# Edge-feature logit pipeline: feature loads moved to the ACT queue and the transpose/dot groups split around the flag and the slot sort

A Trainium2 kernel in raw Bass, reviewed for correctness before it was run.

## The reference

~~~python
import numpy as np
import jax
import jax.numpy as jnp
def _softmax(x, axis=-1):
    return jax.nn.softmax(x, axis=axis)
def _gelu(x):
    return jax.nn.gelu(x, approximate=True)
def _silu(x):
    return jax.nn.silu(x)
def _sigmoid(x):
    return jax.nn.sigmoid(x)
def _layernorm(x, axis=-1, eps=1e-05):
    m = jnp.mean(x, axis=axis, keepdims=True)
    v = jnp.var(x, axis=axis, keepdims=True)
    return (x - m) / jnp.sqrt(v + eps)
def _scatter_add(tgt, idx, src, axis=0):
    return tgt.at[idx].add(src)
def _segment_sum(src, seg, n):
    return jax.ops.segment_sum(src, seg, n)
kernel_name = 'mk_gnn_preln_d4_gnn_r32_b36eef'
def setup_inputs(seed: int=0):
    np.random.seed(seed)
    _w = jnp.asarray
    def _rec_inputs():
        import jax
        import jax.numpy as jnp
        _gk = jax.random.key(seed)
        x = -0.000202 + 1 * jax.random.normal(jax.random.fold_in(_gk, 1), (3125, 64), jnp.float32)
        _s = jax.random.randint(jax.random.fold_in(_gk, 2), (25000,), 0, 3125, jnp.int32)
        _d = jax.random.randint(jax.random.fold_in(_gk, 3), (25000,), 0, 3125, jnp.int32)
        _loop = jnp.arange(3125, dtype=jnp.int32)
        src = jnp.concatenate([_s, _d, _loop])
        dst = jnp.concatenate([_d, _s, _loop])
        _o = jnp.argsort(dst, stable=True)
        src = src[_o]
        dst = dst[_o]
        edge_attr_64 = 9.41057e-06 + 1 * jax.random.normal(jax.random.fold_in(_gk, 12), (53125, 64), jnp.float32)
        edge_weight = jax.random.uniform(jax.random.fold_in(_gk, 13), (53125,), jnp.float32, 0.0, 1)
        node_vec1 = jax.random.uniform(jax.random.fold_in(_gk, 14), (3125, 1), jnp.float32, 0.0, 0.999993)
        node_vec1_n2 = jax.random.uniform(jax.random.fold_in(_gk, 15), (3125, 1), jnp.float32, 0.0, 0.999993)
        return (x, src, dst, edge_attr_64, edge_weight, node_vec1, node_vec1_n2)
    x, src, dst, edge_attr_64, edge_weight, node_vec1, node_vec1_n2 = _rec_inputs()
    def _L0_gnn_setup():
        import jax, jax.numpy as jnp
        import numpy as np
        K = 10
        ALPHA = 0.1
        N_NODES = 3125
        N_EDGES = 31250
        D_FEAT = 64
        key = jax.random.key(seed)
        k1, k2, k3 = jax.random.split(key, 3)
        feat = jax.random.normal(k1, (N_NODES, D_FEAT), dtype=jnp.float32)
        edge_src = jax.random.randint(k2, (N_EDGES,), 0, N_NODES, dtype=jnp.int32)
        edge_dst = jax.random.randint(k3, (N_EDGES,), 0, N_NODES, dtype=jnp.int32)
        return {'feat': feat, 'edge_src': edge_src, 'edge_dst': edge_dst}
    _L0_gnn_all = _L0_gnn_setup()
    _L0_gnn_in = {k: v for k, v in _L0_gnn_all.items() if k in ()}
    del _L0_gnn_all
    def _L1_gnn_setup():
        import jax, jax.numpy as jnp
        import numpy as np
        N_NODES = 50000
        N_EDGES = 25000
        EMB = 64
        HEADS = 4
        key = jax.random.key(seed)
        k1, k2, k3, k4, k5, k6 = jax.random.split(key, 6)
        scale = 1.0 / np.sqrt(EMB)
        return {'embeds': jax.random.normal(k1, (N_NODES, EMB), dtype=jnp.float32), 'rows': jax.random.randint(k2, (N_EDGES,), 0, N_NODES, dtype=jnp.int64), 'cols': jax.random.randint(k3, (N_EDGES,), 0, N_NODES, dtype=jnp.int64), 'qTrans': jax.random.normal(k4, (EMB, EMB), dtype=jnp.float32) * scale, 'kTrans': jax.random.normal(k5, (EMB, EMB), dtype=jnp.float32) * scale, 'vTrans': jax.random.normal(k6, (EMB, EMB), dtype=jnp.float32) * scale}
    _L1_gnn_all = _L1_gnn_setup()
    _L1_gnn_in = {k: v for k, v in _L1_gnn_all.items() if k in ('qTrans', 'kTrans', 'vTrans')}
    del _L1_gnn_all
    def _L2_gnn_setup():
        import jax, jax.numpy as jnp
        import numpy as np
        N_NODES = 50000
        N_EDGES = 25000
        D_IN = 64
        D_OUT = 64
        key = jax.random.key(seed)
        ks = jax.random.split(key, 8)
        feat = jax.random.normal(ks[0], (N_NODES, D_IN), dtype=jnp.float32)
        weight = jax.random.uniform(ks[1], (N_EDGES,), dtype=jnp.float32)
        W_self = jax.random.normal(ks[2], (D_OUT, D_IN), dtype=jnp.float32) * 0.1
        b_self = jax.random.normal(ks[3], (D_OUT,), dtype=jnp.float32) * 0.1
        W_neigh = jax.random.normal(ks[4], (D_OUT, D_IN), dtype=jnp.float32) * 0.1
        b_neigh = jax.random.normal(ks[5], (D_OUT,), dtype=jnp.float32) * 0.1
        src = jax.random.randint(ks[6], (N_EDGES,), 0, N_NODES, dtype=jnp.int64)
        dst = jax.random.randint(ks[7], (N_EDGES,), 0, N_NODES, dtype=jnp.int64)
        return {'feat': feat, 'weight': weight, 'W_self': W_self, 'b_self': b_self, 'W_neigh': W_neigh, 'b_neigh': b_neigh, 'src': src, 'dst': dst}
    _L2_gnn_all = _L2_gnn_setup()
    _L2_gnn_in = {k: v for k, v in _L2_gnn_all.items() if k in ('W_self', 'b_self', 'W_neigh', 'b_neigh')}
    del _L2_gnn_all
    def _L3_gnn_setup():
        import jax, jax.numpy as jnp
        import numpy as np
        N = 3125
        E = 100000
        D = 64
        key = jax.random.key(seed)
        k = jax.random.split(key, 7)
        weight = jax.random.normal(k[0], (N, D), dtype=jnp.float32) * 0.05
        ps_w = jax.random.normal(k[1], (1, D), dtype=jnp.float32) * 0.1
        review_feat = jax.random.normal(k[2], (E, D), dtype=jnp.float32)
        cj = jax.random.uniform(k[3], (N, 1), dtype=jnp.float32)
        ci = jax.random.uniform(k[4], (N, 1), dtype=jnp.float32)
        src = jax.random.randint(k[5], (E,), 0, N, dtype=jnp.int32)
        dst = jax.random.randint(k[6], (E,), 0, N, dtype=jnp.int32)
        return {'weight': weight, 'ps_w': ps_w, 'review_feat': review_feat, 'cj': cj, 'ci': ci, 'src': src, 'dst': dst}
    _L3_gnn_all = _L3_gnn_setup()
    _L3_gnn_in = {k: v for k, v in _L3_gnn_all.items() if k in ('ps_w',)}
    del _L3_gnn_all
    return {'x': x, 'src': src, 'dst': dst, 'edge_attr_64': edge_attr_64, 'edge_weight': edge_weight, 'node_vec1': node_vec1, 'node_vec1_n2': node_vec1_n2, 'L1_gnn_qTrans': _L1_gnn_in['qTrans'], 'L1_gnn_kTrans': _L1_gnn_in['kTrans'], 'L1_gnn_vTrans': _L1_gnn_in['vTrans'], 'L2_gnn_W_self': _L2_gnn_in['W_self'], 'L2_gnn_b_self': _L2_gnn_in['b_self'], 'L2_gnn_W_neigh': _L2_gnn_in['W_neigh'], 'L2_gnn_b_neigh': _L2_gnn_in['b_neigh'], 'L3_gnn_ps_w': _L3_gnn_in['ps_w']}
def reference(x, src, dst, edge_attr_64, edge_weight, node_vec1, node_vec1_n2, L1_gnn_qTrans, L1_gnn_kTrans, L1_gnn_vTrans, L2_gnn_W_self, L2_gnn_b_self, L2_gnn_W_neigh, L2_gnn_b_neigh, L3_gnn_ps_w):
    import jax
    import jax.numpy as jnp
    def _L0_gnn_ref(feat, edge_src, edge_dst):
        import jax, jax.numpy as jnp
        import numpy as np
        K = 10
        ALPHA = 0.1
        N_NODES = 3125
        N_EDGES = 31250
        D_FEAT = 64
        n = feat.shape[0]
        deg = jax.ops.segment_sum(jnp.ones_like(edge_dst, dtype=feat.dtype), edge_dst, num_segments=n)
        norm = jnp.power(jnp.clip(deg, 1.0, None), -0.5)[:, None]
        feat_0 = feat
        h = feat
        for _ in range(K):
            msg = h[edge_src] * norm[edge_src]
            agg = jax.ops.segment_sum(msg, edge_dst, num_segments=n)
            h = (1.0 - ALPHA) * (agg * norm) + ALPHA * feat_0
        return h
    def _L1_gnn_ref(embeds, rows, cols, qTrans, kTrans, vTrans):
        import jax, jax.numpy as jnp
        import numpy as np
        N_NODES = 50000
        N_EDGES = 25000
        EMB = 64
        HEADS = 4
        n_nodes = embeds.shape[0]
        head_dim = EMB // HEADS
        rowEmb = embeds[rows]
        colEmb = embeds[cols]
        q = (rowEmb @ qTrans).reshape(-1, HEADS, head_dim)
        k = (colEmb @ kTrans).reshape(-1, HEADS, head_dim)
        v = (colEmb @ vTrans).reshape(-1, HEADS, head_dim)
        att = jnp.einsum('ehd,ehd->eh', q, k)
        att = jnp.clip(att, -10.0, 10.0)
        expAtt = jnp.exp(att)
        attNorm = jax.ops.segment_sum(expAtt, rows, num_segments=n_nodes)[rows]
        att = expAtt / (attNorm + 1e-08)
        res = (att[:, :, None] * v).reshape(-1, EMB)
        out = jax.ops.segment_sum(res, rows, num_segments=n_nodes)
        return out
    def _L2_gnn_ref(feat, weight, W_self, b_self, W_neigh, b_neigh, src, dst):
        import jax, jax.numpy as jnp
        import numpy as np
        N_NODES = 50000
        N_EDGES = 25000
        D_IN = 64
        D_OUT = 64
        n = feat.shape[0]
        msg = feat[src] * weight[:, None]
        neigh_sum = jax.ops.segment_sum(msg, dst, num_segments=n)
        deg = jax.ops.segment_sum(jnp.ones_like(weight), dst, num_segments=n)
        h_neigh = neigh_sum / jnp.maximum(deg, 1.0)[:, None]
        rst = feat @ W_self.T + b_self + (h_neigh @ W_neigh.T + b_neigh)
        return rst
    def _L3_gnn_ref(weight, ps_w, review_feat, cj, ci, src, dst):
        import jax, jax.numpy as jnp
        import numpy as np
        N = 3125
        E = 100000
        D = 64
        feat = weight * cj
        pa = jax.nn.sigmoid(review_feat @ ps_w.T)
        msg = pa * feat[src]
        h = jax.ops.segment_sum(msg, dst, num_segments=weight.shape[0])
        return h * ci
    h = jnp.maximum(_layernorm(x, axis=-1), 0.0)
    x = x + _L0_gnn_ref(h, src, dst)
    h = jnp.maximum(_layernorm(x, axis=-1), 0.0)
    x = x + _L1_gnn_ref(h, src, dst, L1_gnn_qTrans, L1_gnn_kTrans, L1_gnn_vTrans)
    h = jnp.maximum(_layernorm(x, axis=-1), 0.0)
    x = x + _L2_gnn_ref(h, edge_weight, L2_gnn_W_self, L2_gnn_b_self, L2_gnn_W_neigh, L2_gnn_b_neigh, src, dst)
    h = jnp.maximum(_layernorm(x, axis=-1), 0.0)
    x = x + _L3_gnn_ref(h, L3_gnn_ps_w, edge_attr_64, node_vec1, node_vec1_n2, src, dst)
    return x
_drawn_inputs = setup_inputs
def setup_inputs(seed=0):
    import zlib
    import numpy as np
    out = dict(_drawn_inputs(seed))
    spreads = {}
    factors = {'edge_weight': 2.773}
    for name, (base, spread) in spreads.items():
        noise = np.random.default_rng([zlib.crc32(name.encode()), seed]).standard_normal(out[name].shape)
        drawn = base * np.exp(spread * noise) if base else spread * noise
        out[name] = jnp.asarray(drawn.astype(out[name].dtype))
    for name, factor in factors.items():
        out[name] = (out[name] * factor).astype(out[name].dtype)
    return out
~~~

## The kernel before

This version passed the check below.

Parts that the change does not touch are left out, as marked.

~~~python
import concourse.bass as bass
from concourse import mybir
from contextlib import ExitStack
F32, F16, BF16, I32 = mybir.dt.float32, mybir.dt.float16, mybir.dt.bfloat16, mybir.dt.int32
SIZE = {F32: 4, I32: 4, F16: 2, BF16: 2}
ALU, ACT, AX = mybir.AluOpType, mybir.ActivationFunctionType, mybir.AxisListType
N, E, D = 3125, 53125, 64
P = 125
T = N // P
J = E // P
HEADS, HD = 4, D // 4
M1 = D + HEADS
TB = 7
NBANK = -(-T // TB)
K0, ALPHA, EPS = 10, 0.1, 1e-5
CJ = 25
ROUND = 12582912.0
L = 128
C = T + 1
Q = T * C
QT = -(-Q // L)
GSCALE = 4096.0
CH = 4
NCH = -(-T // CH)
JT = J // T
JP = JT + 1
BT = 5
W2 = 2 * C
JH = 9
TA = 14
AG = [4] * 6 + [2]
KG = [14, 12]
SU = 5
OW = L
CP = C // 2
def graph_net(nc, x, src, dst, edge_attr, edge_weight, cj, ci,
              wq, wk, wv, w_self, b_self, w_neigh, b_neigh, ps_w, out):
    ctx = ExitStack()
    with ctx:
        def sb(name, shape, dt=F32):
            return ctx.enter_context(nc.sbuf_tensor(name, shape, dt))
        def sem(name):
            return ctx.enter_context(nc.semaphore(name))
        g_table = nc.dram_tensor("g_table", [N, D], F32).ap()
        kv_table = nc.dram_tensor("kv_table", [N, 2 * D], F32).ap()
        slot_rows = nc.dram_tensor("slot_rows", [3, Q * L], BF16).ap()
        w_table = nc.dram_tensor("w_table", [L * Q, 2], F32).ap()
        edge_place = nc.dram_tensor("edge_place", [E, 3], F32).ap()
# ... lines 49 to 52 left out
        base = base_room[0:P, 0:T * D].rearrange("p (t f) -> p t f", t=T)
        hl_room = sb("hl_room", [L, 2 * KG[0] * OW])
        part_room = sb("part_room", [L, 2 * Q])
        part = part_room[:, 0:2 * CH * P].rearrange("p (a n) -> p a n", a=2)
# ... lines 57 to 59 left out
        slot_i = sb("slot_i", [P, J], I32)
        wpa = sb("wpa", [P, J, 2])
        mean = sb("mean", [P, T])
        var = sb("var", [P, T])
# ... lines 64 to 91 left out
        class Carver:
            def __init__(self, at=0):
                self.at = at
            def __call__(self, shape, dt=F32):
# ... lines 96 to 104 left out
                v = v[:, 0:n]
                if len(shape) == 3:
                    v = v.rearrange("p (a b) -> p a b", a=shape[1])
                if len(shape) == 4:
                    v = v.rearrange("p (a b c) -> p a b c", a=shape[1], b=shape[2])
                return v
        adj = arena[0:P, :].bitcast(F16)[:, 0:T * N].rearrange("p (s d) -> p s d", s=T)
        hl = hl_room[:, 0:2 * T * D].bitcast(F16).rearrange("p (a t f) -> p a t f", a=2, t=T)
        rowbc = hl_room[0:P, 0:C * L].bitcast(BF16).rearrange("p (e n) -> p e n", e=2)
        rowT = part_room[:, 0:3 * QT * L // 2].bitcast(BF16).rearrange("p (e c r) -> p e c r", e=3, c=QT)
        wsl = part_room[:, :].rearrange("p (q c) -> p q c", c=2)
        adj_oh = [[hl_room[:, (2 * g + e) * KG[0] * OW // 2:(2 * g + e) * KG[0] * OW // 2 + n * OW // 2].bitcast(BF16)
                   .rearrange("p (a r b) -> p a r b", a=n // 2, b=2) for e in range(2)] for g, n in enumerate(KG)]
        ea_in = hl_room[0:P, 0:2 * CJ * D].rearrange("p (b x) -> p b x", b=2)
        eaT = part_room[:, 0:2 * 4 * P].rearrange("p (b n) -> p b n", b=2)
        cv = Carver()
        src_i, dst_i = cv([P, J], I32), cv([P, J], I32)
# ... lines 122 to 161 left out
        g_dstf, g_w, g_pa, g_z = cv([P, J]), cv([P, J]), cv([P, J]), cv([P, J])
        ea = cv([P, 2, CJ * D])
        node_i, node_f = cv([P, N], I32), cv([P, N])
        hit = cv([P, N])
        idx_s, idx_d = cv([P, 1], I32), cv([P, 1], I32)
        rows, rows_q = cv([P, 2 * D]), cv([P, D])
        qk, att, att2, msg = cv([P, D]), cv([P, HEADS]), cv([P, HEADS]), cv([P, M1])
        zeros = cv([P, 512])
        cv = Carver(arena.shape[1] - T * 3 * M1 - T * 3 * D - 8)
        edge_end = cv.at
        sums = cv([P, T, 3 * M1])
        parts = cv([P, T, 2, 3 * D], F16)
        cv = Carver()
        G1 = cv([L, 2, C, 3 * D])
        G1m = [cv([L, C, M1]), h_room[:, :].rearrange("p (c f) -> p c f", c=C)]
        logit = cv([L, C, HEADS])
        msg1 = cv([L, 2, C, 3 * M1], BF16)
        prod = base_room[:, :].rearrange("p (c f) -> p c f", c=C)
        ohT = cv([P, 2, 2, C * L], BF16)
        ohd_words = cv([L, 2, CP * OW * 2], BF16)
        ohd = [ohd_words[:, g].rearrange("p (a r b) -> p a r b", a=CP, b=2) for g in range(2)]
        assert cv.at <= edge_end
        cv = Carver()
        msgf = cv([L, 2, C, D])
        msg2 = cv([L, 2, C, 2 * D], F16)
        assert cv.at <= 2 * C * 3 * D
        def pairs(lanes, n):
            return lanes.rearrange("p (a b) -> p a b", b=2).unsqueeze(2).to_broadcast([L, n // 2, OW, 2])
        def nodes(n):
            return rep2[:, :, :].unsqueeze(1).to_broadcast([L, n // 2, OW, 2])
        ps = ctx.enter_context(nc.psum_tensor("ps", [L, 8, 512], F32))
        acc = ps[:, 2:2 + NBANK, :]
        EA_BLOCKS = -(-CJ * D // L)
        EA_GROUPS = [(c, a, min(4, EA_BLOCKS - a)) for c in range(J // CJ) for a in range(0, EA_BLOCKS, 4)]
        EA_EARLY = 16
        class Sems(dict):
            def __missing__(self, name):
                self[name] = sem(name)
                return self[name]
        S = Sems()
        block = ctx.enter_context(nc.Block())
        PASSES = ["deg"] + ["l0"] * K0 + ["l1", "l2", "l3"]
        WIDTH = {"deg": 1, "l0": D, "l1": M1, "l2": D, "l3": D}
        GROUPS = {"l1": [2] * (C // 2), "l2": [7, 6, 6, 7], "l3": [7, 6, 6, 7]}
        RING = 6
        BANKS = [0, 1, 6, 7]
        PLAN = [(stage, owners[(a // per) % len(owners)], a, min(per, n - a))
                for stage, n, per, owners in (("l1_h", T, 4, "va"), ("l1_qkv", T, 2, "va"), ("l2_cat", T, 4, "va"),
                                              ("l2_w", 1, 1, "v"), ("l2_out", T, 8, "v"))
                for a in range(0, n, per)]
        def turn(g):
            return sum(p[1] == PLAN[g][1] for p in PLAN[:g + 1])
        def fill(stage, emit):
            for g, (name, owner, first, n) in enumerate(PLAN):
                if name == stage:
                    if g >= len(BANKS):
                        nc.tensor.wait_ge(S["taken_" + PLAN[g - len(BANKS)][1]], turn(g - len(BANKS)))
                    for k in range(n):
                        last = emit(first + k, k, n, BANKS[g % len(BANKS)])
                    last.then_inc(S["bank_full"], 1)
        def take(eng, me, stage, copy):
            for g, (name, owner, first, n) in enumerate(PLAN):
                if name == stage and owner == me:
                    eng.wait_ge(S["bank_full"], g + 1)
                    copy(first, n, BANKS[g % len(BANKS)]).then_inc(S["taken_" + me], 1)
        def all_taken(eng, stage):
            for g, (name, owner, first, n) in enumerate(PLAN):
                if name == stage and not any(p[0:2] == (stage, owner) for p in PLAN[g + 1:]):
                    eng.wait_ge(S["taken_" + owner], turn(g))
        def path(eng):
            eng.wait_ge(S["flag_ready"], 1)
            return eng.value_load(flag[0:1, 0:1], min_val=0, max_val=1)
        LAST = 4
        ROOMS = {"l1": 1, "l2": 2, "l3": 2}
# ... lines 236 to 243 left out
            with eng.Fori(0, (T - start) // 2) as i:
                for u in range(2):
                    body(i * 2 + (start + u), (start + u) % 2, range(last + 1))
            for s in range(T, T + last):
                body(s, s % 2, [k for k in range(last + 1) if s - k < T])
        @block.sync
        def _(sp):
            sp.dma_start(src_i, src.rearrange("(p j) -> p j", p=P)).then_inc(S["idx_in"], 16)
            sp.dma_start(dst_i, dst.rearrange("(p j) -> p j", p=P)).then_inc(S["idx_in"], 16)
            sp.dma_start(xs[:, :, :], x.rearrange("(t p) f -> p t f", p=P)).then_inc(S["x_in"], 16)
            sp.dma_start(edge_w, edge_weight.rearrange("(p j) -> p j", p=P)).then_inc(S["edge_in"], 16)
            with nc.allow_non_contiguous_dma("node vectors of one column"):
                sp.dma_start(cjs[:, :], cj.rearrange("(t p) o -> p (t o)", p=P)).then_inc(S["par_in"], 16)
                sp.dma_start(cis[:, :], ci.rearrange("(t p) o -> p (t o)", p=P)).then_inc(S["par_in"], 16)
            sp.dma_start(wqkv[:, 0:D], wq).then_inc(S["par_in"], 16)
            sp.dma_start(wqkv[:, D:2 * D], wk).then_inc(S["par_in"], 16)
            sp.dma_start(wqkv[:, 2 * D:], wv).then_inc(S["par_in"], 16)
            sp.dma_start(w2raw[:, 0:D], w_self).then_inc(S["par_in"], 16)
            sp.dma_start(w2raw[:, D:], w_neigh).then_inc(S["par_in"], 16)
            sp.dma_start(bias2[:, 0:D], b_self.rearrange("(o f) -> o f", o=1)).then_inc(S["par_in"], 16)
            sp.dma_start(bias2[:, D:], b_neigh.rearrange("(o f) -> o f", o=1)).then_inc(S["par_in"], 16)
            sp.dma_start(psw[:, :], ps_w.rearrange("o f -> (o f)").partition_broadcast(P)).then_inc(S["par_in"], 16)
            sp.wait_ge(S["psw2_clear"], 1)
            with nc.allow_non_contiguous_dma("two columns of the edge projection"):
                for e in range(2):
                    sp.dma_start(psw2[e * D:(e + 1) * D, e:e + 1], ps_w.rearrange("o f -> f o")).then_inc(S["psw2_in"], 16)
            sp.wait_ge(S["blank_ready"], 1)
            sp.dma_start(w_table.rearrange("(r q) c -> r (q c)", r=L), blank).then_inc(S["w_cleared"], 16)
            ea_v = edge_attr.rearrange("(p j) f -> p (j f)", p=P)
            for c in range(J // CJ):
                if c >= 2:
                    sp.wait_ge(S["ea_used"], c - 1)
                sp.dma_start(hl_room[0:P, (c % 2) * CJ * D:(c % 2 + 1) * CJ * D], ea_v[:, c * CJ * D:(c + 1) * CJ * D]
                             ).then_inc(S[f"ea_in{c % 2}"], 16)
            way = path(sp)
            def load_rows(p, tables):
                free = ROOMS[p]
                sp.sem_inc(S[p + "_ohT"], free)
                if p == "l1":
                    sp.sem_inc(S["l1_first"], 1)
                def body(d, par, on):
                    if 0 in on:
                        for e, tab in enumerate(tables):
                            room = e if p == "l1" else par
                            sp.wait_ge(S["l1_first" if p == "l1" and e == 0 else p + "_ohT"], d + 1)
                            sp.dma_start(rowbc[:, room], slot_rows[tab, bass.ds(d * (C * L), C * L)].partition_broadcast(P)
                                         ).then_inc(S[p + f"_row{room}"], 16)
                tile_steps(sp, body)
                sp.wait_ge(S[p + "_ohT"], T + free)
            with sp.If(way < 1):
                sp.wait_ge(S["rowT_ready"], 6)
                for e in range(3):
                    full = Q // L
                    sp.dma_start(slot_rows[e, 0:full * L * L].rearrange("(c q r) -> q c r", q=L, r=L),
                                 rowT[:, e, 0:full, :]).then_inc(S["rows_out"], 16)
                    sp.dma_start(slot_rows[e, full * L * L:Q * L].rearrange("(q r) -> q r", r=L),
                                 rowT[0:Q - full * L, e, full, :]).then_inc(S["rows_out"], 16)
            with sp.Else():
                sp.dma_start(g_src, src.rearrange("(p j) -> p j", p=P)).then_inc(S["g_in"], 16)
                sp.dma_start(g_dst, dst.rearrange("(p j) -> p j", p=P)).then_inc(S["g_in"], 16)
                sp.dma_start(g_w, edge_weight.rearrange("(p j) -> p j", p=P)).then_inc(S["g_in"], 16)
                for c in range(J // CJ):
                    if c >= 2:
                        sp.wait_ge(S["g_ea_used"], c - 1)
                    sp.dma_start(ea[:, c % 2], ea_v[:, c * CJ * D:(c + 1) * CJ * D]).then_inc(S[f"g_ea_in{c % 2}"], 16)
                for n in range(K0):
                    sp.wait_ge(S["table_ready"], n + 1)
# ... lines 311 to 335 left out
        def _(pool):
# ... lines 337 to 369 left out
            with pool.If(way < 1):
                pool.wait_ge(S["pa_ready"], 1)
                pool.wait_ge(S["w_cleared"], 16)
                for g in range(J // SU):
                    if g >= 2:
                        pool.wait_ge(S[f"w_out{g % 2}"], g // 2 * (16 * SU))
                    for u in range(g * SU, (g + 1) * SU):
                        pool.indirect_dma_start(w_table, bass.IndirectOffsetOnAxis(slot_i[:, u:u + 1], 0), wpa[:, u], None
                                                ).then_inc(S[f"w_out{g % 2}"], 16)
                pool.wait_ge(S["w_out0"], 16 * SU * (J // SU // 2 + 1))
# ... lines 380 to 391 left out
        def _(act):
# ... lines 393 to 395 left out
            def edge_layer(p):
                groups = GROUPS[p]
                ng = len(groups)
                m1 = 3 * M1 if p == "l1" else 2 * D
                if p == "l1":
# ... lines 401 to 404 left out
                def body(s, par, on):
                    def rows(a, b):
                        for m in range(a, b):
# ... lines 408 to 410 left out
                            act.activation(G1[:, 1 - par, 2 * m:2 * m + 2, :],
                                           ps[:, m % RING, 0:2 * 3 * D].rearrange("p (c f) -> p c f", c=2),
                                           ACT.Copy).then_inc(S["l1_rows"], 1)
                    if p == "l1":
                        if 1 in on:
                            rows(0, RING)
                        if 3 in on:
                            act.wait_ge(S["l1_left"], s - 2)
                            act.activation(msg1[:, 1 - par, :, M1:2 * M1], G1m[1 - par], ACT.Copy).then_inc(S["l1_mid"], 1)
                        if 2 in on:
                            act.wait_ge(S["l1_logit"], s - 1)
                            act.wait_ge(S["l1_low"], s - 1)
                            act.activation(G1m[par][:, :, D:M1], logit, ACT.Exp).then_inc(S["l1_exp"], 1)
                        if 1 in on:
                            rows(RING, ng)
                        if 2 in on:
                            act.wait_ge(S["l1_val"], s + 1)
                            act.wait_ge(S["l1_scat"], s - 1)
                            act.activation(msg1[:, par, :, 0:M1], G1m[par], ACT.Copy).then_inc(S["l1_high"], 1)
                    elif 2 in on:
                        act.wait_ge(S[p + "_low"], s - 1)
                        act.wait_ge(S[p + "_gath"], (s - 2) * ng + 3 * ng)
                        for k in range(groups[-1]):
                            c = C - groups[-1] + k
                            last = act.activation(msgf[:, par, c, :], ps[:, ng - 1, k * D:(k + 1) * D], ACT.Copy,
                                                  scale=wsl[:, bass.ds((s - 2) * C + c, 1), 0 if p == "l2" else 1])
                        last.then_inc(S[p + "_last_rows"], 1)
                        act.wait_ge(S[p + "_last_rows"], s)
                        act.wait_ge(S[p + "_rows"], (s - 1) * (ng - 1) + (ng - 1))
                        act.wait_ge(S[p + "_scat"], s - 1)
                        act.activation(msg2[:, par, :, 0:D], msgf[:, par], ACT.Copy).then_inc(S[p + "_high"], 1)
                    if 4 in on:
                        act.wait_ge(S[p + "_scat"], s - 1)
                        act.activation(sums[:, bass.ds(s - 4, 1), 0:m1], ps[0:P, RING + par, 0:m1].unsqueeze(1),
                                       ACT.Copy).then_inc(S[p + "_sums"], 1)
                tile_steps(act, body)
            for g, (c, first, n) in enumerate(EA_GROUPS):
                act.wait_ge(S["ea_T"], g + 1)
                if g >= 2:
                    act.wait_ge(S["ea_dot"], g - 1)
                act.activation(eaT[:, g % 2, 0:n * P], ps[:, 5 + g % 2, 0:n * P], ACT.Copy).then_inc(S["ea_turned"], 1)
            act.wait_ge(S["ea_dot"], len(EA_GROUPS))
            act.activation(wpa[:, :, 1], ps[0:P, 7, 0:J], ACT.Sigmoid).then_inc(S["pa_ready"], 1)
            way = path(act)
            with act.If(way < 1):
                act.dma_start(edge_place.rearrange("(p j) c -> p (j c)", p=P), place.rearrange("p j c -> p (j c)")
                              ).then_inc(S["place_out"], 16)
                act.activation(rep2[:, :, :], iota_h[:, 0:OW].unsqueeze(2).to_broadcast([L, OW, 2]), ACT.Copy).then_inc(S["rep_ready"], 1)
                act.wait_ge(S["place_out"], 16)
                act.dma_start(placed, edge_place.rearrange("(b r p) c -> r b (p c)", r=BT * JT, p=P)).then_inc(S["place_back"], 16)
            std_of_var(1)
            with act.If(way < 1):
                for e in range(3):
                    for hlf in range(2):
                        act.wait_ge(S["rowT_ps"], 2 * e + hlf + 1)
                        n = min(4, QT - 4 * hlf)
                        for c in range(4 * hlf, 4 * hlf + n):
                            k = min(L, Q - c * L)
                            last = act.activation(rowT[0:k, e, c, :], ps[0:k, 2 + 2 * e + hlf, (c % 4) * L:(c % 4 + 1) * L], ACT.Copy)
                        last.then_inc(S["rowT_ready"], 1)
                act.sem_inc(S["adj_taken"], 6)
                with act.Fori(0, T) as d:
                    for g in range(6):
                        act.wait_ge(S["adj_mm"], d * 7 + (g + 8))
                        act.activation(adj[:, 4 * g:4 * g + 4, bass.ds(d * P, P)],
                                       ps[0:P, g, 0:4 * P].rearrange("p (s d) -> p s d", s=4), ACT.Copy).then_inc(S["adj_taken"], 1)
            std_of_var(2)
            with act.If(way < 1):
                act.wait_ge(S["g_ready"], 1)
                act.activation(base, h, ACT.Copy, scale=ALPHA).then_inc(S["base_ready"], 1)
                act.sem_inc(S["mains_taken"], NCH)
                def chunks(i):
                    for u in range(2):
                        for c in range(NCH):
                            n = u * NCH + c
                            act.wait_ge(S["mains"], i * (2 * NCH) + (n + 1))
                            act.wait_ge(S["combined"], i * (2 * NCH) + (n + 1))
                            w = min(CH, T - CH * c) * P
                            act.activation(part[:, n % 2, 0:w], ps[:, c, 0:w], ACT.Copy).then_inc(S["mains_taken"], 1)
                act.wait_ge(S["rows_out"], 96)
                with act.Fori(0, K0 // 2) as i:
                    chunks(i)
            with act.Else():
                act.wait_ge(S["g_z_ready"], 1)
                act.activation(g_pa, g_z, ACT.Sigmoid).then_inc(S["g_pa_ready"], 1)
            std_of_var(3)
            take(act, "a", "l1_h", lambda t, n, b: act.activation(
                hT[:, t:t + n, :], ps[0:D, b, 0:n * P].rearrange("p (t n) -> p t n", t=n), ACT.Copy))
            take(act, "a", "l1_qkv", lambda t, n, b: act.activation(
                kvs[:, t:t + n, :], ps[0:P, b, 0:n * 3 * D].rearrange("p (t n) -> p t n", t=n), ACT.Copy))
            with act.If(way < 1):
                for i in range(3):
                    act.wait_ge(S["scaled"], 1)
                    act.activation(parts[:, :, 0, i * D:(i + 1) * D], kvs[:, :, i * D:(i + 1) * D], ACT.Copy,
                                   scale=top_r[0:P, i:i + 1]).then_inc(S["high_ready"], 1)
                edge_layer("l1")
# ... lines 507 to 511 left out
            with act.If(way < 1):
                act.wait_ge(S["scaled"], 2)
                act.activation(parts[:, :, 0, 0:D], h, ACT.Copy, scale=GSCALE).then_inc(S["high_ready"], 1)
                edge_layer("l2")
            act.wait_ge(S["l2_done"], 1)
            act.activation(cat[:, :, 0:D], h, ACT.Copy).then_inc(S["cat_norm"], 1)
            take(act, "a", "l2_cat", lambda t, n, b: act.activation(
                catT[:, t:t + n, :], ps[:, b, 0:n * P].rearrange("p (t n) -> p t n", t=n), ACT.Copy))
            std_of_var(5)
            with act.If(way < 1):
                act.wait_ge(S["scaled"], 3)
                act.activation(parts[:, :, 0, 0:D], h, ACT.Copy, scale=top_r[0:P, 0:1]).then_inc(S["high_ready"], 1)
                edge_layer("l3")
        @block.vector
        def _(vec):
# ... lines 527 to 607 left out
            def edge_layer(p, chain):
                ng = len(GROUPS[p])
                ends = 2 if p == "l1" else 1
                lanes = sls_h if p == "l1" else dl_h
# ... lines 612 to 659 left out
                def layer23(s, par, on):
# ... lines 661 to 664 left out
                    if 2 in on:
                        vec.wait_ge(S[p + "_low"], s - 1)
                        c = 0
                        for m, n in enumerate(GROUPS[p][:-1]):
                            vec.wait_ge(S[p + "_gath"], (s - 2) * ng + (2 * ng + m + 1))
                            w = wsl[:, bass.ds((s - 2) * C + c, n), 0 if p == "l2" else 1]
# ... lines 671 to 752 left out
            vec.wait_ge(S["edge_in"], 16)
            vec.tensor_copy(wpa[:, :, 0], edge_w)
            vec.tensor_copy(lane[:, :], lane_i[:, :])
            step(vec.tensor_copy(iota_h[:, :], iota_i))
# ... lines 757 to 763 left out
            with vec.If(way < 1):
# ... lines 765 to 797 left out
                vec.tensor_scalar(bits_a, bits.bitcast(I32), 23, None, ALU.logical_shift_right)
                fast(vec.tensor_scalar(bits_b, bits.bitcast(I32), 16, 127, ALU.logical_shift_right, ALU.bitwise_and))
                vec.tensor_copy(sl, bits_a)
                fast(vec.tensor_copy(dl, bits_b))
                fast(vec.tensor_scalar(sl, sl, -1.0, None, ALU.add))
                fast(vec.tensor_scalar(bits, sl, -1.0, None, ALU.is_equal))
                fast(vec.tensor_tensor(dl, dl, bits, ALU.subtract))
                vec.tensor_copy(sl_h[:, :], sl)
                vec.tensor_copy(dl_h[:, :], dl)
                for tab, tab_s in ((sl, sl_s), (dl, dl_s)):
                    by_tile = tab[:, :].rearrange("p (d c) -> p c d", c=C)
                    vec.tensor_copy(tab_s[:, :, 0:T], by_tile[:, 0:T, :])
                    fast(vec.tensor_copy(tab_s[:, :, T], by_tile[:, T, :]))
                fast(vec.tensor_copy(sls_h[:, :].rearrange("p (s c) -> p s c", c=C), sl_s))
                vec.sem_inc(S["slots_ready"], 1)
                def one_hots(d, half):
                    c, n = sum(KG[:half]), KG[half]
                    for e, lanes in enumerate((sl_h, dl_h)):
                        vec.tensor_tensor(adj_oh[half][e], nodes(n), pairs(lanes[:, bass.ds(d * C + c, n)], n),
                                          ALU.is_equal).then_inc(S["adj_oh"], 1)
                def finish(d, used):
                    vec.wait_ge(S["adj_mm"], used)
                    vec.tensor_copy(adj[:, T - 1, bass.ds(d * P, P)], ps[0:P, 6, 0:P]).then_inc(S["adj_last"], 1)
                    vec.tensor_copy(deg[:, bass.ds(d, 1)], ps[0:P, 7, 0:1])
                    vec.wait_ge(S["adj_last"], d + 1)
                    vec.wait_ge(S["adj_taken"], d * 6 + 12)
                    here = adj[:, bass.ds(d, 1), bass.ds(d * P, P)].rearrange("p s d -> p (s d)")
                    vec.tensor_tensor(here, here, ps[0:P, 6, P:2 * P], ALU.add).then_inc(S["adj_done"], 1)
                vec.wait_ge(S["ea_used"], J // CJ)
                one_hots(0, 0)
                one_hots(0, 1)
                with vec.Fori(0, T - 1) as i:
                    vec.wait_ge(S["adj_used"], i + 1)
                    one_hots(i + 1, 0)
                    finish(i, i * 7 + 14)
                    one_hots(i + 1, 1)
                finish(T - 1, (T - 1) * 7 + 14)
                vec.wait_ge(S["adj_done"], T + 1)
                fast(vec.tensor_scalar(deg[:, :], deg[:, :], 1.0, None, ALU.max))
            with vec.Else():
                gen = Chain("gen_step")
                vec.sem_inc(S["g_src_free"], 1)
                vec.sem_inc(S["scattered"], 1)
                vec.wait_ge(S["g_in"], 48)
                vec.tensor_copy(g_dstf, g_dst)
                vec.tensor_copy(g_srcf, g_src)
                vec.wait_ge(S["g_pool"], 2)
                gen(vec.tensor_copy(node_f, node_i))
                for c in range(J // CJ):
                    vec.wait_ge(S[f"g_ea_in{c % 2}"], 16 * (c // 2 + 1))
                    ea_c = ea[:, c % 2].rearrange("p (j f) -> p j f", j=CJ)
                    gen(vec.tensor_tensor(ea_c, ea_c, psw[:, :].unsqueeze(1).to_broadcast([P, CJ, D]), ALU.mult))
                    vec.tensor_reduce(g_z[:, c * CJ:(c + 1) * CJ], ea_c, AX.X, ALU.add).then_inc(S["g_ea_used"], 1)
                vec.wait_ge(S["g_ea_used"], J // CJ)
                vec.sem_inc(S["g_z_ready"], 1)
                gather_aggregate("deg")
                gen(vec.tensor_scalar(deg[:, :], agg[:, 0:T, 0], 1.0, None, ALU.max))
# ... lines 855 to 972 left out
        def _(pe):
# ... lines 974 to 995 left out
            def edge_layer(p, n_parts):
                groups = GROUPS[p]
                ng = len(groups)
                w = 3 * D if p == "l1" else D
                m1 = 3 * M1 if p == "l1" else 2 * D
# ... lines 1001 to 1038 left out
                def body(s, par, on):
                    c = 0
                    if 4 in on and p != "l1":
                        scatter(s - 4, par, 0, C)
                    for m, n in enumerate(groups):
                        if 1 in on:
                            gather(s - 1, 1 - par, m, c, n)
                        if 4 in on and p == "l1" and m == RING - 1:
                            scatter(s - 4, par, 0, C)
                        c += n
                tile_steps(pe, body)
            pe.wait_ge(S["pool_step"], 13)
            pe.wait_ge(S["psw2_in"], 32)
            def edge_turn(g):
                c, first, n = EA_GROUPS[g]
                if first == 0:
                    pe.wait_ge(S[f"ea_in{c % 2}"], 16 * (c // 2 + 1))
                if g >= 2:
                    pe.wait_ge(S["ea_turned"], g - 1)
                for k in range(n):
                    w = min(L, CJ * D - (first + k) * L)
                    last = pe.transpose(ps[0:w, 5 + g % 2, k * P:(k + 1) * P], ea_in[:, c % 2, (first + k) * L:(first + k) * L + w],
                                        ident[0:P, 0:P])
                last.then_inc(S["ea_T"], 1)
            def edge_dot(g):
                c, first, n = EA_GROUPS[g]
                pe.wait_ge(S["ea_turned"], g + 1)
                for k in range(n):
                    j = c * CJ + (first + k) * 2
                    m = min(2, (c + 1) * CJ - j)
                    last = pe.matmul(ps[0:P, 7, j:j + m], eaT[0:m * D, g % 2, k * P:(k + 1) * P], psw2[0:m * D, 0:m], start=True, stop=True)
                last.then_inc(S["ea_dot"], 1)
                if first + n == EA_BLOCKS:
                    pe.sem_inc(S["ea_used"], 1)
            def edge_logits(a, b):
                for g in range(a, b):
                    edge_turn(g)
                    if g:
                        edge_dot(g - 1)
            edge_logits(0, EA_EARLY)
            pe.wait_ge(S["first_d"], 1)
            pe.matmul(ps[0:P, 0, 0:P], ones[0:P, 0:P], first_d, start=True, stop=True).then_inc(S["first_ps"], 1)
            pe.wait_ge(S["link_ready"], 1)
            pe.matmul(ps[0:P, 1, 0:T], link_m, run_end, start=True, stop=True).then_inc(S["carry_ps"], 1)
            edge_logits(EA_EARLY, len(EA_GROUPS))
            edge_dot(len(EA_GROUPS) - 1)
            pe.wait_ge(S["bad_ready"], 1)
            pe.matmul(ps[0:1, 2, 0:1], run_end[:, 0:1], ones[0:P, 0:1], start=True, stop=True).then_inc(S["bad_ps"], 1)
            way = path(pe)
            with pe.If(way < 1):
                pe.wait_ge(S["place_back"], 16)
                n = BT * JT
                for c in range(3):
                    for b in range(T // BT):
                        last = pe.transpose(ps[0:P, c, b * n:(b + 1) * n],
                                            placed[:, b, :].rearrange("r (p c) -> r c p", c=3)[:, c, :], ident[0:n, 0:n])
                    last.then_inc(S["place_T"], 1)
                pe.sem_inc(S["sorted"], 2)
                pe.matmul(ps[:, 3, 0:TA * C], zero_c[:, 0:L], zero_c[:, 0:TA * C], start=True, stop=True)
                pe.matmul(ps[:, 4, 0:(T - TA + 1) * C], zero_c[:, 0:L], zero_c[:, 0:(T - TA + 1) * C], start=True, stop=True)
                def sort_tile(t, par, early, late):
                    pe.wait_ge(S["to_slot"], t + 2)
                    pe.wait_ge(S["to_lane"], t + 1)
                    for k in range(JT):
                        first, bank = early if k < JH else late
                        o = first * C if bank == 3 else (first - (TA - 1)) * C
                        last = pe.matmul(ps[:, bank, bass.ds(o, W2)], to_lane[par][:, k // 2, :, k % 2], to_col[par][:, k // 2, :, k % 2],
                                         start=False, stop=True, skip_group_check=True)
                    last.then_inc(S["sorted"], 1)
                sort_tile(0, 0, (0, 3), (0, 3))
                with pe.Fori(0, (TA - 2) // 2) as i:
                    for u in range(2):
                        sort_tile(i * 2 + (u + 1), (u + 1) % 2, (i * 2 + u, 3), (i * 2 + (u + 1), 3))
                sort_tile(TA - 1, (TA - 1) % 2, (TA - 2, 3), (TA - 1, 4))
                with pe.Fori(0, (T - 1 - TA) // 2) as i:
                    for u in range(2):
                        sort_tile(i * 2 + (TA + u), (TA + u) % 2, (i * 2 + (TA + u - 1), 4), (i * 2 + (TA + u), 4))
                sort_tile(T - 1, (T - 1) % 2, (T - 2, 4), (T - 2, 4))
                pe.wait_ge(S["slots_ready"], 1)
                for e, tab in enumerate((sl, dl_s.rearrange("p s c -> p (s c)"), sl_s.rearrange("p s c -> p (s c)"))):
                    for c in range(QT):
                        k = min(L, Q - c * L)
                        last = pe.transpose(ps[0:k, 2 + 2 * e + c // 4, (c % 4) * L:(c % 4 + 1) * L], tab[:, c * L:c * L + k], ident[:, :])
                        if c in (3, QT - 1):
                            last.then_inc(S["rowT_ps"], 1)
                pe.wait_ge(S["rowT_ready"], 6)
                pe.sem_inc(S["adj_mm"], 7)
                pe.sem_inc(S["adj_done"], 1)
                with pe.Fori(0, T) as d:
                    def degree(k):
                        half, at = (0, k) if k < KG[0] else (1, k - KG[0])
                        return pe.matmul(ps[:, 7, 0:1], adj_oh[half][1][:, at // 2, :, at % 2], ones_b[:, :], start=(k == 0), stop=(k == C - 1))
                    k = 0
                    for g, n in enumerate(AG):
                        if g < 6:
                            pe.wait_ge(S["adj_taken"], d * 6 + (g + 1))
                        for j in range(n):
                            half, at = (0, k) if k < KG[0] else (1, k - KG[0])
                            if at == 0:
                                pe.wait_ge(S["adj_oh"], d * 4 + (2 * half + 2))
                            last = pe.matmul(ps[:, g, j * P:(j + 1) * P], adj_oh[half][0][:, at // 2, :, at % 2],
                                             adj_oh[half][1][:, at // 2, 0:P, at % 2], start=True, stop=True)
                            if k == KG[0] - 1:
                                pe.wait_ge(S["adj_done"], d + 1)
                                for e in range(KG[0]):
                                    last = degree(e)
                                last.then_inc(S["adj_used"], 1)
# ... lines 1146 to 1150 left out
                def combine(n, odd, c):
# ... lines 1152 to 1155 left out
                    last.then_inc(S["combined"], 1)
                def iteration(n, u, first):
                    for c in range(NCH):
                        w = min(CH, T - CH * c) * P
                        pe.wait_ge(S["mains_taken"], n + (c + 1))
                        for s in range(T):
                            if c == 0 and s % CH == 0:
                                if s == CH * (NCH // 2) and not first:
                                    combine(n + (-1), (u + 1 + NCH - 1) % 2, NCH - 1)
                                pe.wait_ge(S["hl_ready"], n + (s // CH + 1))
# ... lines 1166 to 1212 left out
_INS = ['x', 'src', 'dst', 'edge_attr_64', 'edge_weight', 'node_vec1', 'node_vec1_n2', 'L1_gnn_qTrans',
        'L1_gnn_kTrans', 'L1_gnn_vTrans', 'L2_gnn_W_self', 'L2_gnn_b_self', 'L2_gnn_W_neigh',
        'L2_gnn_b_neigh', 'L3_gnn_ps_w']
def kernel(**inputs):
# ... lines 1217 to 1222 left out
    for name in _INS:
        a = _np.ascontiguousarray(inputs[name])
        arrays[f"in_{name}_dram"] = a
        args.append(nc.dram_tensor(f"in_{name}_dram", a.shape, _mybir.dt.from_np(a.dtype), kind="ExternalInput").ap())
    args.append(nc.dram_tensor("out_dram", (N, D), F32, kind="ExternalOutput").ap())
# ... lines 1228 to 1231 left out
~~~

## The change

The 68 edge-feature groups (transpose on TensorE, copy on ScalarE, dot with `psw2`) used to finish before the path flag was read. They now run in four stretches: groups 0 to 21, 22 to 39, 40 to 53 while the placement round trip through DRAM is in flight, and 54 to 67 after the slot sort, while VectorE builds the slot tables. ScalarE issues the feature loads itself, as soon as it has seen the last transpose of a chunk, so the `ea_used` handshake with the SP queue goes away. The sigmoid into `wpa` and its `pa_ready` signal follow the last stretch, and `pa_ready` now guards the reuse of `hl_room`.

~~~diff
--- before.py
+++ after.py
@@ -192,9 +192,10 @@
         ps = ctx.enter_context(nc.psum_tensor("ps", [L, 8, 512], F32))
         acc = ps[:, 2:2 + NBANK, :]
         EA_BLOCKS = -(-CJ * D // L)
         EA_GROUPS = [(c, a, min(4, EA_BLOCKS - a)) for c in range(J // CJ) for a in range(0, EA_BLOCKS, 4)]
-        EA_EARLY = 16
+        EA_RUN, EA_FLAG, EA_SORT = 22, 40, 54
+        ea_v = edge_attr.rearrange("(p j) f -> p (j f)", p=P)
         class Sems(dict):
             def __missing__(self, name):
                 self[name] = sem(name)
                 return self[name]
@@ -268,14 +269,8 @@
                 for e in range(2):
                     sp.dma_start(psw2[e * D:(e + 1) * D, e:e + 1], ps_w.rearrange("o f -> f o")).then_inc(S["psw2_in"], 16)
             sp.wait_ge(S["blank_ready"], 1)
             sp.dma_start(w_table.rearrange("(r q) c -> r (q c)", r=L), blank).then_inc(S["w_cleared"], 16)
-            ea_v = edge_attr.rearrange("(p j) f -> p (j f)", p=P)
-            for c in range(J // CJ):
-                if c >= 2:
-                    sp.wait_ge(S["ea_used"], c - 1)
-                sp.dma_start(hl_room[0:P, (c % 2) * CJ * D:(c % 2 + 1) * CJ * D], ea_v[:, c * CJ * D:(c + 1) * CJ * D]
-                             ).then_inc(S[f"ea_in{c % 2}"], 16)
             way = path(sp)
             def load_rows(p, tables):
                 free = ROOMS[p]
                 sp.sem_inc(S[p + "_ohT"], free)
@@ -443,24 +438,36 @@
                         act.wait_ge(S[p + "_scat"], s - 1)
                         act.activation(sums[:, bass.ds(s - 4, 1), 0:m1], ps[0:P, RING + par, 0:m1].unsqueeze(1),
                                        ACT.Copy).then_inc(S[p + "_sums"], 1)
                 tile_steps(act, body)
-            for g, (c, first, n) in enumerate(EA_GROUPS):
-                act.wait_ge(S["ea_T"], g + 1)
-                if g >= 2:
-                    act.wait_ge(S["ea_dot"], g - 1)
-                act.activation(eaT[:, g % 2, 0:n * P], ps[:, 5 + g % 2, 0:n * P], ACT.Copy).then_inc(S["ea_turned"], 1)
-            act.wait_ge(S["ea_dot"], len(EA_GROUPS))
-            act.activation(wpa[:, :, 1], ps[0:P, 7, 0:J], ACT.Sigmoid).then_inc(S["pa_ready"], 1)
+            def load_features(c):
+                act.dma_start(hl_room[0:P, (c % 2) * CJ * D:(c % 2 + 1) * CJ * D], ea_v[:, c * CJ * D:(c + 1) * CJ * D]
+                              ).then_inc(S[f"ea_in{c % 2}"], 16)
+            def turned_features(a, b):
+                for g in range(a, b):
+                    c, first, n = EA_GROUPS[g]
+                    act.wait_ge(S["ea_T"], g + 1)
+                    if g >= 2:
+                        act.wait_ge(S["ea_dot"], g - 1)
+                    act.activation(eaT[:, g % 2, 0:n * P], ps[:, 5 + g % 2, 0:n * P], ACT.Copy).then_inc(S["ea_turned"], 1)
+                    if first + n == EA_BLOCKS and c + 2 < J // CJ:
+                        load_features(c + 2)
+            load_features(0)
+            load_features(1)
+            turned_features(0, EA_FLAG)
             way = path(act)
             with act.If(way < 1):
                 act.dma_start(edge_place.rearrange("(p j) c -> p (j c)", p=P), place.rearrange("p j c -> p (j c)")
                               ).then_inc(S["place_out"], 16)
                 act.activation(rep2[:, :, :], iota_h[:, 0:OW].unsqueeze(2).to_broadcast([L, OW, 2]), ACT.Copy).then_inc(S["rep_ready"], 1)
                 act.wait_ge(S["place_out"], 16)
                 act.dma_start(placed, edge_place.rearrange("(b r p) c -> r b (p c)", r=BT * JT, p=P)).then_inc(S["place_back"], 16)
+                turned_features(EA_FLAG, EA_SORT)
             std_of_var(1)
             with act.If(way < 1):
+                turned_features(EA_SORT, len(EA_GROUPS))
+                act.wait_ge(S["ea_dot"], len(EA_GROUPS))
+                act.activation(wpa[:, :, 1], ps[0:P, 7, 0:J], ACT.Sigmoid).then_inc(S["pa_ready"], 1)
                 for e in range(3):
                     for hlf in range(2):
                         act.wait_ge(S["rowT_ps"], 2 * e + hlf + 1)
                         n = min(4, QT - 4 * hlf)
@@ -822,9 +829,9 @@
                     vec.wait_ge(S["adj_last"], d + 1)
                     vec.wait_ge(S["adj_taken"], d * 6 + 12)
                     here = adj[:, bass.ds(d, 1), bass.ds(d * P, P)].rearrange("p s d -> p (s d)")
                     vec.tensor_tensor(here, here, ps[0:P, 6, P:2 * P], ALU.add).then_inc(S["adj_done"], 1)
-                vec.wait_ge(S["ea_used"], J // CJ)
+                vec.wait_ge(S["pa_ready"], 1)
                 one_hots(0, 0)
                 one_hots(0, 1)
                 with vec.Fori(0, T - 1) as i:
                     vec.wait_ge(S["adj_used"], i + 1)
@@ -1067,26 +1074,24 @@
                     j = c * CJ + (first + k) * 2
                     m = min(2, (c + 1) * CJ - j)
                     last = pe.matmul(ps[0:P, 7, j:j + m], eaT[0:m * D, g % 2, k * P:(k + 1) * P], psw2[0:m * D, 0:m], start=True, stop=True)
                 last.then_inc(S["ea_dot"], 1)
-                if first + n == EA_BLOCKS:
-                    pe.sem_inc(S["ea_used"], 1)
             def edge_logits(a, b):
                 for g in range(a, b):
                     edge_turn(g)
                     if g:
                         edge_dot(g - 1)
-            edge_logits(0, EA_EARLY)
+            edge_logits(0, EA_RUN)
             pe.wait_ge(S["first_d"], 1)
             pe.matmul(ps[0:P, 0, 0:P], ones[0:P, 0:P], first_d, start=True, stop=True).then_inc(S["first_ps"], 1)
             pe.wait_ge(S["link_ready"], 1)
             pe.matmul(ps[0:P, 1, 0:T], link_m, run_end, start=True, stop=True).then_inc(S["carry_ps"], 1)
-            edge_logits(EA_EARLY, len(EA_GROUPS))
-            edge_dot(len(EA_GROUPS) - 1)
+            edge_logits(EA_RUN, EA_FLAG)
             pe.wait_ge(S["bad_ready"], 1)
             pe.matmul(ps[0:1, 2, 0:1], run_end[:, 0:1], ones[0:P, 0:1], start=True, stop=True).then_inc(S["bad_ps"], 1)
             way = path(pe)
             with pe.If(way < 1):
+                edge_logits(EA_FLAG, EA_SORT)
                 pe.wait_ge(S["place_back"], 16)
                 n = BT * JT
                 for c in range(3):
                     for b in range(T // BT):
@@ -1113,8 +1118,10 @@
                 with pe.Fori(0, (T - 1 - TA) // 2) as i:
                     for u in range(2):
                         sort_tile(i * 2 + (TA + u), (TA + u) % 2, (i * 2 + (TA + u - 1), 4), (i * 2 + (TA + u), 4))
                 sort_tile(T - 1, (T - 1) % 2, (T - 2, 4), (T - 2, 4))
+                edge_logits(EA_SORT, len(EA_GROUPS))
+                edge_dot(len(EA_GROUPS) - 1)
                 pe.wait_ge(S["slots_ready"], 1)
                 for e, tab in enumerate((sl, dl_s.rearrange("p s c -> p (s c)"), sl_s.rearrange("p s c -> p (s c)"))):
                     for c in range(QT):
                         k = min(L, Q - c * L)
~~~

## The check

The check is the build for the chip, then a run in the instruction-level simulator with its race detector on. The run must end, and the outputs must be finite and agree with the reference within bounds. The ways it can end:

A. it passes
B. a data race: two accesses to the same memory (SBUF, PSUM or DRAM) that nothing orders, a PSUM bank conflict among them
C. a semaphore race: a wait that different increments can meet, or an increment or clear that is not ordered with a wait and can change what the wait sees
D. deadlock or hang: instructions wait on each other for ever, whether the build finds the cycle, the simulator stops, or the run times out
E. NaN or inf turns up in an output or on the way
F. wrong values: finite, but they differ from the reference by more than the check allows
G. a read of memory that was never written or still holds another tile's data, or an access out of bounds
H. the build refuses the kernel: no space, an operand or instruction that the hardware rules do not allow, or a check of the builder such as low-precision accumulation
I. the chip stops the program with an error

## The review, before the run

Counts. J // CJ = 17 chunks and EA_BLOCKS = 13, so there are four groups per chunk (4, 4, 4, 1) and 68 groups. PE runs 0–22, 22–40, 40–54 and 54–68, then `edge_dot(67)`. ACT runs 0–40, 40–54 and 54–68. Both sides cover each group once.

Loads. `load_features(c + 2)` fires at g = 4c+3, after `act.wait_ge(S["ea_T"], g + 1)`. All of PE's reads of that half of `ea_in` are therefore complete. Chunks 0 to 16 are each loaded once. Each `ea_in` semaphore has one DMA in flight, because PE waited for the earlier one before the transposes that release the next. Safe.

Stalls at the cuts. At 40, PE has done turn 39 and dot 38. ACT's copy of group 39 needs `ea_dot` >= 38, which dot 37 gives. At 54, ACT's group 53 needs 52, given by dot 51. Turn 54 then needs `ea_turned` >= 53, and dot 53 needs 54. The stretch 40–54 stands before PE's `place_back` wait, and ACT issues that DMA before its own stretch. No cycle is visible.

`hl_room`. VectorE's one-hots overwrite `ea_in` after `vec.wait_ge(S["pa_ready"], 1)`. That follows `ea_dot` >= 68, hence every transpose and load. Safe.

`part_room`. `rowT` covers `eaT`, but ACT writes `rowT` only after its own wait for `ea_dot` 68. Safe.

Banks 3 and 4 (sort) and 0 to 2 (placement) are disjoint from banks 5, 6 and 7 of the feature work. The feature matmuls' `start=True` clears bits only in their own bank, so the sort's open sums survive.

Banks 5 and 6 are reused by the row transposes. `edge_dot(67)` waited for `ea_turned` >= 68, so ACT's reads of both are finished. Safe.

Bank 7 is the place to distrust. ACT reads it in `act.activation(wpa[:, :, 1], ps[0:P, 7, 0:J], ACT.Sigmoid)`, 125 partitions by 425 columns, after `ea_dot` reaches 68. PE, once `edge_dot(67)` has issued, waits only for `slots_ready` and runs the transposes into `ps[0:k, 2 + 2 * e + c // 4, ...]`. For e = 2, c = 4 that is bank 7, columns 0–127 on 128 partitions. For c = 5 it is bank 7, columns 128–255 on 10 partitions. Both overlap the sigmoid's source.

A wait on something that follows the sigmoid would have to order the two. `slots_ready` comes from VectorE, which raises it after the sort and its table work. In the lines shown it waits for `pa_ready` only afterwards, just before `one_hots(0, 0)`. ACT's other signal after the sigmoid is `rowT_ready`, and PE waits for that only after all eighteen transposes. ACT's `rowT_ps` wait orders the opposite direction.

The earlier version had this order for free. The sigmoid preceded the `rep2` activation on ACT, `rep_ready` presumably led to the one-hots of the sort, and PE waited for those through `to_lane`. Moving the sigmoid behind the sort removes that chain. VectorE's table work now runs beside groups 54–67, so `slots_ready` may already be set when PE arrives.

In time, twelve transposes into banks 2 to 5 and four into bank 6 come before bank 7, so the sigmoid may well finish first and the values may be right. That is luck, not order. The Trainium skill's PSUM page says that hardware does not arbitrate a TensorE write against a ScalarE read of one bank and quadrant, and raises a collision error instead.

Only the omitted VectorE lines before `slots_ready` could close this, with a wait on `pa_ready` or on Pool work behind it. Nothing in the earlier version needed one there.

The later `degree` matmuls in bank 7 are safe, since they wait for one-hots that follow `pa_ready`. Dtypes, shapes and numerics of the moved work are unchanged.

Chances: A 15%, B 74%, C 2%, D 4%, E 1%, F 1%, G 1%, H 1%, I 1%.

Forecast: B

## The result

The version failed with a data race.

~~~text
PsumBankConflict: PSUM bank conflict (core 0): Activation READ(ps) and the earlier PE WRITE(ps) both use PSUM bank 7, partitions 0-31, and nothing orders them: the earlier instruction is PE instruction #905 and engine Activation is only synchronized with PE instructions through #887. Two engines may not access one 2048-byte PSUM bank within the same 32-partition quadrant at the same time, reads included and whether or not their bytes overlap (here partitions 0-9 on PE and 0-124 on Activation): the bank is one single-ported RAM per partition and the hardware does not arbitrate. On trn2 the NEFF runs to completion and NRT reports TRAINIUM_NC_ERROR_TYPE_PSUM_COLLISION (NRT_EXEC_COMPLETED_WITH_ERR, code 1004), a colliding read can return corrupted data and a colliding Activation or DVE write is mostly dropped; measured for every pairing of a PE write, an Activation read or write and a DVE read or write in one block, clean across quadrants and across banks. Order the two with a semaphore wait, or put them on different banks. (neuron-cc's scheduler fences such pairs, in a pass concourse does not run; Tile serializes the accesses to each PSUM bank.)
Prior Instruction I-6457 :  PE Matmult out=[dt.float32@ps_set+3712:[[4096, 10], [1, 128]]] in=[dt.float32@ident_set:[[128, 128], [1, 128]], dt.float32@arena_set+36113:[[39063, 128], [1, 10]]] start_tensor_calc=True stop_tensor_calc=True is_transpose=True tile_size=(128, 32) tile_position=(0, 0)  update:S[rowT_ps]++1
Current Instruction I-2164 : ACT Activation wait:S[ea_dot]>=68 out=[dt.float32@wpa_set+1:[[850, 125], [2, 425]]] in=[dt.float32@ps_set+3584:[[4096, 125], [1, 425]], 0, 1, 0] func=ActivationFunctionType.Sigmoid  update:S[pa_ready]++1
~~~

## The repair

A later version passed the same check. Against the failing version:

~~~diff
--- before.py
+++ after.py
@@ -1115,18 +1115,19 @@
                     for u in range(2):
                         sort_tile(i * 2 + (u + 1), (u + 1) % 2, (i * 2 + u, 3), (i * 2 + (u + 1), 3))
                 sort_tile(TA - 1, (TA - 1) % 2, (TA - 2, 3), (TA - 1, 4))
                 with pe.Fori(0, (T - 1 - TA) // 2) as i:
                     for u in range(2):
                         sort_tile(i * 2 + (TA + u), (TA + u) % 2, (i * 2 + (TA + u - 1), 4), (i * 2 + (TA + u), 4))
                 sort_tile(T - 1, (T - 1) % 2, (T - 2, 4), (T - 2, 4))
                 edge_logits(EA_SORT, len(EA_GROUPS))
                 edge_dot(len(EA_GROUPS) - 1)
+                pe.wait_ge(S["pa_ready"], 1)
                 pe.wait_ge(S["slots_ready"], 1)
                 for e, tab in enumerate((sl, dl_s.rearrange("p s c -> p (s c)"), sl_s.rearrange("p s c -> p (s c)"))):
                     for c in range(QT):
                         k = min(L, Q - c * L)
                         last = pe.transpose(ps[0:k, 2 + 2 * e + c // 4, (c % 4) * L:(c % 4 + 1) * L], tab[:, c * L:c * L + k], ident[:, :])
                         if c in (3, QT - 1):
                             last.then_inc(S["rowT_ps"], 1)
                 pe.wait_ge(S["rowT_ready"], 6)
                 pe.sem_inc(S["adj_mm"], 7)
~~~

## Why

The fault is a missing order between one ScalarE read and two TensorE writes in PSUM bank 7. The logits of all 425 columns are collected there by `edge_dot`. ScalarE reads them once, in `act.activation(wpa[:, :, 1], ps[0:P, 7, 0:J], ACT.Sigmoid)`, after `act.wait_ge(S["ea_dot"], len(EA_GROUPS))`.

The change moves the last stretch of feature groups, and with it the sigmoid, behind the slot sort. On PE the next work after `edge_dot(len(EA_GROUPS) - 1)` is now `pe.wait_ge(S["slots_ready"], 1)` and the 18 row transposes into bank `2 + 2 * e + c // 4`. With Q = 650 and QT = 6, e = 2 puts c = 4 and c = 5 into bank 7.

The tool's write matches c = 5. Its offset 3712 is 7 × 512 + 128, so bank 7, column 128. Its 10 partitions are 650 − 640. The sigmoid's offset 3584 is 7 × 512.

The numbers of the instructions fit too. ScalarE is synchronized with PE through #887 and the named transpose is #905, a distance of 18. That is the number of row transposes if separate waits are not counted, and it makes #887 the matmul that raises `ea_dot` to 68.

Nothing shown tells PE, before these transposes, that the sigmoid has finished. `slots_ready` is raised by VectorE ahead of its own `vec.wait_ge(S["pa_ready"], 1)`. PE's wait on `rowT_ready` comes after all 18 transposes. So, once `ea_dot` has reached 68 and `slots_ready` is set, the sigmoid and the transposes are free to run in either order or together. In the tool's record the PE write is the earlier access.

If the two bank-7 transposes land first, the sigmoid reads slot-table values in place of logits: columns 0–127 on all 125 partitions, and columns 128–255 on partitions 0–9. That wrong `pa` would go into `wpa`, which Pool scatters to `w_table`. No run shown compared outputs in that state.

The repair adds one line, `pe.wait_ge(S["pa_ready"], 1)`, before the row transposes. `pa_ready` is attached to the sigmoid itself, so PE now starts the two bank-7 transposes after the read has completed. This is a true order and not a silenced check. It makes no cycle, because the sigmoid needs only `ea_dot` at 68, which PE raises before it waits. Every other line of the change stays as it was and the version passes. The ScalarE feature loads, the cuts at 22, 40 and 54, and the removal of `ea_used` therefore did not have to be altered; what opened the fault is that the last stretch and its sigmoid now stand behind the sort without this wait.

By the code, the same wait placed just before the transpose with e = 2, c = 4 would also suffice (not run). So would moving VectorE's existing wait on `pa_ready` ahead of `vec.sem_inc(S["slots_ready"], 1)` (not run).

Two things stay open. Which chain ordered the pair in the earlier version runs partly through lines left out: there the sigmoid stood before the `rep2` activation and before the DMA behind `place_back`. And the message does not say why PE was ahead of ScalarE in this run.

## On a chip

Yes, if the bank-7 transposes meet the sigmoid or come before it; no time shown says which happens. The Trainium skill's page on PSUM reports that a TensorE write overlapping a ScalarE read in one bank and quadrant raises PSUM_COLLISION, with the run ending in status 1004 and mostly wrong data for the reader. From the code, transposes that finish before the sigmoid starts would do harm without any collision, since the logits in the overlapping columns would already be overwritten.

## The review in hindsight

The review named the fault and the letter. The deciding step was to work out the destination of the row transposes for each e and c. It found "bank 7, columns 128–255 on 10 partitions", which is the write the tool reports.

It then looked for an event that follows the sigmoid and that PE waits on. It closed `slots_ready` by its place before `vec.wait_ge(S["pa_ready"], 1)`, and `rowT_ready` by its place after the transposes. It also stated the one condition that could have saved the version, a wait in the omitted VectorE lines, and the tool's "nothing orders them" answers it.

One remark, put as a possibility, is not borne out by the tool's record: "the sigmoid may well finish first and the values may be right". It counted the sixteen transposes ahead of bank 7 but had no time for either engine, and the tool lists the PE write as the earlier access. The forecast did not rest on that remark.

## What to carry to other kernels

When work on one engine is moved later, list every PSUM bank it reads and find the next writer of each bank on the other engines. Ask which semaphore that writer waits on that is raised by the completion of the moved read or of something ordered after it. A wait by the reader on the old writer does not hold back the next writer. Count by bank and 32-partition quadrant, as the Trainium skill's PSUM page advises, because disjoint columns of one bank still conflict.
